# Wider token-id scratch rows, bounds-checked weight and bias loads in place of conditional ones, and renumbered SBUF blocks in a routed pair-weight kernel

A Trainium2 kernel in raw Bass, reviewed for correctness before it was run.

## The reference

~~~python
import numpy as np
import jax
import jax.numpy as jnp
def _softmax(x, axis=-1):
    return jax.nn.softmax(x, axis=axis)
def _gelu(x):
    return jax.nn.gelu(x, approximate=True)
def _silu(x):
    return jax.nn.silu(x)
def _sigmoid(x):
    return jax.nn.sigmoid(x)
def _layernorm(x, axis=-1, eps=1e-05):
    m = jnp.mean(x, axis=axis, keepdims=True)
    v = jnp.var(x, axis=axis, keepdims=True)
    return (x - m) / jnp.sqrt(v + eps)
def _scatter_add(tgt, idx, src, axis=0):
    return tgt.at[idx].add(src)
def _segment_sum(src, seg, n):
    return jax.ops.segment_sum(src, seg, n)
kernel_name = 'mk_seq_preln_d1_jaxref_r2_728c2d'
def setup_inputs(seed: int=0):
    np.random.seed(seed)
    _w = jnp.asarray
    def _L0_attn_setup():
        import jax, jax.numpy as jnp
        import numpy as np
        FP32_EPS = 1.1920929e-07
        def rms_norm(x):
            return x * jax.lax.rsqrt(jnp.mean(x * x, axis=-1, keepdims=True) + FP32_EPS)
        key = jax.random.key(seed)
        k1, k2, k3, k4 = jax.random.split(key, 4)
        n_embd, n_qkv = (512, 512)
        B, T = (4, 4096)
        def casted_init(k, out_f, in_f):
            s = 3.0 ** 0.5 * in_f ** (-0.5)
            return jax.random.uniform(k, (out_f, in_f), jnp.float32, -s, s)
        return {'x': jax.random.normal(k1, (B, T, n_embd), jnp.float32), 'w_qkv': casted_init(k2, 3 * n_qkv, n_embd), 'w_swiglu': casted_init(k3, 2 * n_embd, n_qkv), 'w_out': casted_init(k4, n_embd, n_embd)}
    _L0_attn_in = _L0_attn_setup()
    def _L0_ffn_setup():
        import jax, jax.numpy as jnp
        import numpy as np
        E = 8
        K = 2
        B, S, H = (4, 1024, 512)
        key = jax.random.key(seed)
        k1, k2, k3 = jax.random.split(key, 3)
        hidden_states = jax.random.normal(k1, (B, S, H), dtype=jnp.float32)
        weight = jax.random.normal(k2, (E, H, H), dtype=jnp.float32) * 0.02
        bias = jnp.zeros((E, H), dtype=jnp.float32)
        router_weight = jax.random.normal(k3, (E, H), dtype=jnp.float32) * 0.01
        router_bias = jnp.zeros((E,), dtype=jnp.float32)
        return {'hidden_states': hidden_states, 'weight': weight, 'bias': bias, 'router_weight': router_weight, 'router_bias': router_bias}
    _L0_ffn_in = _L0_ffn_setup()
    _d = {'L0_attn_x': _L0_attn_in['x'], 'L0_attn_w_qkv': _L0_attn_in['w_qkv'], 'L0_attn_w_swiglu': _L0_attn_in['w_swiglu'], 'L0_attn_w_out': _L0_attn_in['w_out'], 'L0_ffn_weight': _L0_ffn_in['weight'], 'L0_ffn_bias': _L0_ffn_in['bias'], 'L0_ffn_router_weight': _L0_ffn_in['router_weight'], 'L0_ffn_router_bias': _L0_ffn_in['router_bias']}
    _x0 = _d['L0_attn_x']
    _d['L0_attn_x'] = jax.random.normal(jax.random.fold_in(jax.random.key(seed), 1), (8, 1024, 512), dtype=_x0.dtype)
    del _x0
    return _d
def reference(L0_attn_x, L0_attn_w_qkv, L0_attn_w_swiglu, L0_attn_w_out, L0_ffn_weight, L0_ffn_bias, L0_ffn_router_weight, L0_ffn_router_bias):
    def _L0_attn_ref(x, w_qkv, w_swiglu, w_out):
        import jax, jax.numpy as jnp
        import numpy as np
        FP32_EPS = 1.1920929e-07
        def rms_norm(x):
            return x * jax.lax.rsqrt(jnp.mean(x * x, axis=-1, keepdims=True) + FP32_EPS)
        qkv = jnp.einsum('btd,ed->bte', rms_norm(x), w_qkv)
        q, k, v = jnp.split(qkv, 3, axis=-1)
        q = rms_norm(q)
        k = rms_norm(k)
        w = jnp.exp(k)
        kv = w * v
        w = jnp.cumsum(w, axis=1)
        kv = jnp.cumsum(kv, axis=1)
        y = kv / (w + 1e-06)
        y = jax.nn.sigmoid(q) * y
        uv = jnp.einsum('bte,fe->btf', y, w_swiglu)
        u, g = jnp.split(uv, 2, axis=-1)
        return x + jnp.einsum('btd,ed->bte', u * jax.nn.silu(g), w_out)
    def _L0_ffn_ref(hidden_states, weight, bias, router_weight, router_bias):
        import jax, jax.numpy as jnp
        import numpy as np
        E = 8
        K = 2
        B, S, H = (4, 1024, 512)
        b, s, h = hidden_states.shape
        flat = hidden_states.reshape(b * s, h)
        logits = flat @ router_weight.T + router_bias
        scores = jax.nn.softmax(logits, axis=-1)
        _, topk_idx = jax.lax.top_k(scores, K)
        y = jnp.einsum('th,ehk->tek', flat, weight) + bias[None]
        sel = jnp.take_along_axis(y, topk_idx[:, :, None], axis=1)
        out = sel.sum(axis=1).reshape(b, s, h)
        return out
    x = L0_attn_x
    x = x + _L0_attn_ref(_layernorm(x, axis=-1), L0_attn_w_qkv, L0_attn_w_swiglu, L0_attn_w_out)
    x = x + _L0_ffn_ref(_layernorm(x, axis=-1), L0_ffn_weight, L0_ffn_bias, L0_ffn_router_weight, L0_ffn_router_bias)
    return x
_drawn_inputs = setup_inputs
def setup_inputs(seed=0):
    import zlib
    import numpy as np
    out = dict(_drawn_inputs(seed))
    spreads = {'L0_ffn_bias': (0.0, 0.1), 'L0_ffn_router_bias': (0.0, 0.1)}
    factors = {'L0_attn_w_qkv': 2.906}
    for name, (base, spread) in spreads.items():
        noise = np.random.default_rng([zlib.crc32(name.encode()), seed]).standard_normal(out[name].shape)
        drawn = base * np.exp(spread * noise) if base else spread * noise
        out[name] = jnp.asarray(drawn.astype(out[name].dtype))
    for name, factor in factors.items():
        out[name] = (out[name] * factor).astype(out[name].dtype)
    return out
~~~

## The kernel before

This version passed the check below.

Parts that the change does not touch are left out, as marked.

~~~python
import numpy as np
import concourse.bass as bass
from concourse import mybir
from contextlib import ExitStack
T = 64
H = 512
E = 8
NP = E * (E - 1) // 2
PAIRS = [(a, b) for a in range(E) for b in range(a + 1, E)]
FIRST = [0] + [sum(E - 1 - c for c in range(a + 1)) for a in range(E - 1)]
BLK = 8
EARLY = 20
LATE = T + NP - 1 - EARLY
STRIDE = 10240
ROW = 528
LN_EPS = 1e-05
RMS_EPS = 1.1920929e-07
Q1 = 1.0 + RMS_EPS
Q0 = LN_EPS * RMS_EPS
MAGIC = 12582912.0
HALF = 0.5 - 1.0 / 256.0
NSR = 8
def build_program(nc, x, xt, wq, wk, wv, wu, wg, wo, wm, bm, wr, br, consts, out):
    f32, f32r = mybir.dt.float32, mybir.dt.float32r
    bf16, u32, i32 = mybir.dt.bfloat16, mybir.dt.uint32, mybir.dt.int32
    ALU = mybir.AluOpType
    ACT = mybir.ActivationFunctionType
    AX = mybir.AxisListType
    NB = T // BLK
    NJ = EARLY + LATE
    Z = T - 1
    EB = NB - 3
    ET = BLK * (EB + 1)
    UNITS = [(a, b, k) for a, b in PAIRS for k in range(4)]
    NU = len(UNITS)
# ... lines 36 to 38 left out
    wmv = wm.rearrange("e (k p) n -> e p k n", p=128)
    slots = [wk, wv, wq, wg, wu, wo]
    x1d = nc.dram_tensor("x1_scratch", [T * 128, ROW], f32).ap()
    x1v = x1d.rearrange("(t p) h -> t p h", p=128)
    pwd = nc.dram_tensor("pair_weights", [NP + 1, 128, 4096], f32).ap()
    pbd = nc.dram_tensor("pair_biases", [NP + 1, H], f32).ap()
    ixd = nc.dram_tensor("token_scratch", [NP * STRIDE, 1], i32).ap()
    ixr = ixd.rearrange("(r c) o -> r (c o)", c=128)
    ctx = ExitStack()
    with ctx:
        def sb(name, shape, dt=f32):
            return ctx.enter_context(nc.sbuf_tensor(name, shape, dt))
        def sem(name):
            return ctx.enter_context(nc.semaphore(name))
        R = sb("R", [128, E * 4096], f32r)
        F = sb("F", [128, 8 * 512], f32r)
        B = sb("B", [128, 28 * 512 + 32])
        def blk(n, m=1):
            at = n * 512 + (32 if n >= 18 else 0)
            return B[:, at:at + m * 512]
        Rf, Ff = R[:, :].bitcast(f32), F[:, :].bitcast(f32)
        X = [blk(0), blk(1), blk(2)]
        WT, KVT, EQT, DD = blk(4), blk(5), blk(6), blk(7)
        XT = [blk(3), sb("XTB", [128, 512])[:, :]]
        CW, CKV, TH_, S1 = blk(8), blk(9), blk(10), blk(11)
        XX = [blk(12 + n) for n in range(4)]
        X1R = [B[:, 16 * 512 + n * ROW:16 * 512 + (n + 1) * ROW] for n in range(2)]
        X1 = [b_[:, 0:512] for b_ in X1R]
        X2 = [blk(18), blk(19)]
        ST = [blk(20, 4), blk(24, 4)]
        UA = blk(20, 4)
        UB = [blk(24), blk(25)]
        SU = [blk(26), blk(27)]
        tab = sb("tab", [128, 3 * NJ + 256])
        idx = tab[:, 0:NJ].bitcast(u32)
        tc, tw = [tab[0:1, (1 + n) * NJ:(2 + n) * NJ].bitcast(i32) for n in range(2)]
        idi = tab[0:LATE, 3 * NJ:3 * NJ + 128].bitcast(i32)
        idf = tab[0:LATE, 3 * NJ + 128:3 * NJ + 256]
        XGA = sb("XGA", [128, 2 * ROW])
        zt = XGA[:, 0:448].bitcast(i32)
        XG = [XGA[:, n * ROW:(n + 1) * ROW] for n in range(2)]
        XG += [B[:, 20 * 512 + 32 + n * ROW:20 * 512 + 32 + (n + 1) * ROW] for n in range(5)]
        XG += [B[:, 12 * 512 + n * ROW:12 * 512 + (n + 1) * ROW] for n in range(3)]
        NXG = len(XG)
        XN = [blk(26), blk(27)]
        YO = [CW, CKV, S1, TH_]
        def fr(n):
            return F[:, n * 512:(n + 1) * 512], Ff[:, n * 512:(n + 1) * 512]
        def w3(slot, part, k, lo=0, n=512):
            at = slot * 4096 + part * 2048 + k * 512 + lo
            return R[:, at:at + n]
        ident = sb("ident", [128, 128])
        one = sb("one", [128, 1])
        ones = one[:, 0:1].broadcast_to([128, 128])
        wrs = sb("wrs", [128, 4, E])
        wrr = sb("wrr", [128, 4, 2 * E], f32r)
        wrf = wrr[:, :, :].bitcast(f32)
        brc = sb("brc", [2 * E, 1])
        LT = sb("LT", [2 * E, 128])
        revf = sb("revf", [128, E])
        seg = sb("seg", [128, NP * BLK], bf16)
        tok = sb("tok", [128, T], i32)
        trib = sb("trib", [128, 128], bf16)
        oneb = sb("oneb", [128, 128], bf16)
        q80 = sb("q80", [128, NP], bf16)
        qrow = sb("qrow", [128, NP])
        qnum = sb("qnum", [128, NP])
        jcol = sb("jcol", [128, 1])
        rc = sb("rc", [1, 4], i32)
        mh = sb("mh", [128, 2])
        hinv = sb("hinv", [128, 1])
# ... lines 110 to 125 left out
        L = sb("L", [128, E, 2 * BLK])
# ... lines 127 to 129 left out
        PM = sb("PM", [128, NP * BLK], bf16)
        INC = sb("INC", [128, NP * BLK], bf16)
        CAR = sb("CAR", [128, NP], bf16)
# ... lines 133 to 137 left out
        pK, pV, pQ, pG, pU, pO, pX, pH = [
            ctx.enter_context(nc.psum_tensor(n, [128, 512], f32))
            for n in ["pK", "pV", "pQ", "pG", "pU", "pO", "pX", "pH"]]
        TA = [pG, pU]
        YB = [pK, pV, pQ]
# ... lines 143 to 151 left out
        SETUP = 7
# ... lines 153 to 174 left out
        MEAN = [pG, pU, pO]
# ... lines 176 to 182 left out
        RM_I = [BLK * b + BLK - 1 + 7 for b in range(NB - 1)]
        RM_I[EB] -= 1
        TT_I, IT_I = RM_I[EB] + 4, RM_I[EB] + 5
        RM_J, TT_J, IT_J = 8, 11, 16
        NEAR = IT_J
        def sync_program(e):
# ... lines 189 to 192 left out
            def load_xt(i):
                if i >= 2:
                    e.wait_ge(s["xl"], i - 1)
                e.dma_start(XT[i % 2], xt[i]).then_inc(dxt[i % 2], 16)
            def load_w(c):
                src = slots[c].rearrange("(k p) n -> p k n", p=128)
                if c < 3:
                    for k in range(4):
                        e.dma_start(raw(c, k), src[:, k, :]).then_inc(dw[c][k], 16)
                else:
                    e.wait_ge(s[f"lo{c - 3}"], 4)
                    e.dma_start(home[c].rearrange("p (k n) -> p k n", k=4), src).then_inc(dw[c], 16)
            def load_consts():
                e.wait_ge(s["setup"], SETUP)
                for n in range(5):
                    e.dma_start(ixd.rearrange("(n p j) o -> n p (j o)", n=5, p=128)[n], zt).then_inc(dix0, 16)
                for o, i_ in ((wrs[:, :, :], wr.rearrange("(k p) e -> p k e", p=128)),
                              (brc[0:E, :], br.rearrange("(e a) -> e a", a=1)),
                              (trib[:, :], consts["tri"]), (oneb[:, :], consts["oneb"]), (revf[:, :], consts["rev"]),
                              (seg[:, :], consts["seg"]), (tok[:, :], consts["tok"]), (q80[:, :], consts["q80"]),
                              (qrow[:, :], consts["qrow"]), (qnum[:, :], consts["qnum"]), (jcol[:, :], consts["jcol"])):
                    e.dma_start(o, i_).then_inc(dconst[1], 16)
            def store(i):
                e.wait_ge(s["x1"], i + 1)
                e.wait_ge(s["x2n"], i + 1)
                e.dma_start(x1v[i], X1R[i % 2]).then_inc(dx1st[i % 2], 16)
            def pair_bias_load():
                e.wait_ge(s["lo4"], 4)
                for a in range(E - 1):
                    n = E - 1 - a
                    e.dma_start(SU[0][FIRST[a]:FIRST[a] + n, :],
                                bm[a:a + 1, :].broadcast_to([n, H])).then_inc(dpbl, 16)
                    e.dma_start(SU[1][FIRST[a]:FIRST[a] + n, :], bm[a + 1:E, :]).then_inc(dpbl, 16)
            def pair_bias_store():
                e.wait_ge(s["pb"], 1)
                e.dma_start(pbd[0:NP, :], SU[0][0:NP, :]).then_inc(dpbs, 16)
            def unit_load(u):
                a, b, k = UNITS[u]
# ... lines 231 to 239 left out
            def unit_store(u):
                a, b, k = UNITS[u]
                e.wait_ge(s["ul"], u + 1)
                at = 6 * 4096 + (u % 4) * 1024
                e.dma_start(pwd[u // 4].rearrange("p (s k n) -> p s k n", s=2, k=4)[:, :, k, :],
                            Rf[:, at:at + 1024].rearrange("p (s n) -> p s n", s=2)).then_inc(dust[u % 4], 16)
            def load_run(r):
                slot = (6 + r) % 8
                code = e.value_load(rc[0:1, r:r + 1], min_val=0, max_val=2 * NP - 1)
                e.dma_start(Rf[:, slot * 4096:(slot + 1) * 4096],
                            pwd[bass.ds(code >> 1, 1), :, :].rearrange("o p n -> p (o n)"),
                            cond=code & 1, max_dma_last_dim=2048).then_inc(drun[r // 2], 16)
                e.dma_start(blk((slot + 2) % 8), pbd[bass.ds(code >> 1, 1), :].broadcast_to([128, H]),
                            cond=code & 1).then_inc(drun[r // 2], 16)
            def load_pair(t):
                if t == 4:
                    e.wait_ge(s["MM"], 4)
                if 2 <= t < 8:
                    e.wait_ge(s[("Km", "Vm", "Qm", "Gm", "Um", "Om")[t - 2]], T)
                if t >= 8:
                    e.wait_ge(s["MM"], t - 7)
                    e.wait_ge(s["xb"], t - 7)
                code = e.value_load(tc[0:1, t:t + 1], min_val=0, max_val=NP * 16 - 1)
                slot, new, pair = code & 7, (code >> 3) & 1, code >> 4
                e.dma_start(Rf[:, bass.ds(slot * 4096, 4096)],
                            pwd[bass.ds(pair, 1), :, :].rearrange("o p n -> p (o n)"),
                            cond=new, max_dma_last_dim=2048).then_inc(dwb[(t - 2) % 8], 16)
                if t < 8:
                    for name in ((), ("xl",), ("kv", "TW"), ("TKV",), ("TQ",), ("yl",))[t - 2]:
                        e.wait_ge(s[name], T)
                e.dma_start(B[:, bass.ds(((slot + 2) & 7) * 512, 512)], pbd[bass.ds(pair, 1), :].broadcast_to([128, H]),
                            cond=new).then_inc(dwb[(t - 2) % 8], 16)
            load_xt(0)
            load_w(0)
            load_x(0)
            load_w(1)
            load_xt(1)
            load_x(1)
# ... lines 278 to 282 left out
            for i in range(T):
                if i + 3 < T:
                    load_x(i + 3)
                if i + 2 < T:
                    load_xt(i + 2)
                if i == 0:
                    load_consts()
                if i >= 2:
                    store(i - 2)
                if i == 2:
                    pair_bias_load()
                for u in units(i - 2):
                    unit_store(u)
                if i == 3:
# ... lines 297 to 325 left out
        def pool_program(p):
            def pool_x(i):
# ... lines 328 to 332 left out
                p.wait_ge(s["pr"], i + 1)
                p.tensor_scalar(r1[:, r:r + 1], pr[:, r, 0:1], 1.0, None, ALU.add).then_inc(s["r1"], 1)
                p.wait_ge(s["r1"], i + 1)
                if i >= 4:
# ... lines 337 to 339 left out
            def rms(i, j):
# ... lines 341 to 346 left out
                if j:
                    p.wait_ge(s["rr1"], i + 1)
                    if i >= NSR:
                        p.wait_ge(s["expq"], i - NSR + 1)
                    p.tensor_scalar(nq[:, r:r + 1], sr[:, r, 1:2], -1.0, None, ALU.mult).then_inc(s["nq"], 1)
            def yl(i):
                p.wait_ge(s["yh"], i + 1)
                if i:
                    p.wait_ge(s["Um"], i)
                p.tensor_tensor(fr(3)[0], DD, fr(2)[1], ALU.subtract).then_inc(s["yl"], 1)
            def x2n(i):
                r = i % NSR
# ... lines 359 to 381 left out
                p.wait_ge(s["uh"], u + 1)
                p.tensor_tensor(lo, SU[u % 2], hi.bitcast(f32), ALU.subtract).then_inc(s["ul"], 1)
            def place(t):
                if t % BLK == 0:
                    p.wait_ge(s["rt"], placed[t // BLK])
                if t == 0:
                    p.wait_ge(dix0, 80)
                    p.wait_ge(dconst[1], 176)
                p.indirect_dma_start(ixd, bass.IndirectOffsetOnAxis(ap=pot[:, t:t + 1], axis=0),
                                     tok[:, t:t + 1], None).then_inc(dscat[t // (ET)], 16)
            def read_ids(late):
                lo, nj = (ET, LATE) if late else (0, EARLY)
                hi = T if late else ET
                p.wait_ge(dscat[late], 16 * (hi - lo))
                p.wait_ge(s["rt"], rows_made[late])
                p.indirect_dma_start(idi[0:nj, :], None, ixr,
                                     bass.IndirectOffsetOnAxis(ap=rowi[0:nj, 0:1], axis=0)).then_inc(did[late], 16)
            def gather(J):
                if J == 0:
                    p.wait_ge(s["rt"], ids_made[0])
                    for t in (ET - 2, ET - 1):
                        p.wait_ge(dx1st[t % 2], nth(t, 2))
                if J == 2:
# ... lines 405 to 414 left out
                p.indirect_dma_start(XG[J % NXG], None, x1d[0:have, :], bass.IndirectOffsetOnAxis(ap=idx[:, J:J + 1], axis=0),
                                     bounds_check=have - 1, oob_is_err=False).then_inc(dg[J % NXG], 16)
            def scatter(J):
                p.wait_ge(s["ya"], J + 1)
                p.indirect_dma_start(od, bass.IndirectOffsetOnAxis(ap=idx[:, J:J + 1], axis=0), YO[J % 4], None,
                                     bounds_check=T * 128 - 1, oob_is_err=False).then_inc(dout[J % 4], 16)
            def split_lo(c):
                for k in range(4):
                    p.wait_ge(s["whi"], 4 * c + k + 1)
                    p.tensor_tensor(w3(c, 1, k), raw(c, k), w3(c, 0, k).bitcast(f32), ALU.subtract).then_inc(s[f"lo{c}"], 1)
            p.wait_ge(s["setup"], SETUP)
            pool_x(0)
            sent = 0
            for i in range(T):
# ... lines 429 to 451 left out
                for b in range(NB - 1):
                    if i > RM_I[b]:
                        for _ in range(4):
                            if sent < BLK * (b + 1):
                                place(sent)
                                sent += 1
                if i == TT_I:
                    read_ids(0)
                if i >= Z - 3:
                    gather(2 * (i - Z + 3))
                    gather(2 * (i - Z + 3) + 1)
            yl(Z)
            x2n(Z - 1)
            gather(8)
            scatter(0)
            scatter(1)
            x2n(Z)
            gather(9)
            asked_ids, asked = False, NXG
            for J in range(3, NJ):
                scatter(J - 1)
                for _ in range(4):
# ... lines 474 to 484 left out
        def scalar_program(a):
# ... lines 486 to 498 left out
            def xh(i):
                a.wait_ge(dxt[i % 2], nth(i, 2))
                if i:
                    a.wait_ge(s["Qm"], i)
                a.activation(fr(0)[0], XT[i % 2], ACT.Copy).then_inc(s["xh"], 1)
            def sq(i, j):
                r = i % NSR
# ... lines 506 to 516 left out
            def expk(i):
                r = i % NSR
                a.wait_ge(s["rr0"], i + 1)
                if i:
                    a.wait_ge(s["TW"], i)
                    a.wait_ge(s["kv"], i)
                a.activation(WT, pK[:, :], ACT.Exp, scale=sr[:, r, 0:1]).then_inc(s["expk"], 1)
            def expq(i):
                r = i % NSR
                a.wait_ge(s["nq"], i + 1)
                if i:
                    a.wait_ge(s["TQ"], i)
                a.activation(EQT, pQ[:, :], ACT.Exp, scale=nq[:, r:r + 1]).then_inc(s["expq"], 1)
            def yh(i):
                a.wait_ge(s["y"], i + 1)
                if i:
                    a.wait_ge(s["Um"], i)
                a.activation(fr(2)[0], DD, ACT.Copy).then_inc(s["yh"], 1)
            def th(i):
                a.wait_ge(s["Gm"], i + 1)
# ... lines 537 to 550 left out
            def lt(i):
                a.wait_ge(s["LG"], i + 1)
                if i:
                    a.wait_ge(s["LTT"], i)
                a.activation(LT[:, :], pX[0:2 * E, 0:128], ACT.Identity, bias=brc[:, 0:1]).then_inc(s["lt"], 1)
            def gh(J):
                a.wait_ge(s["GT"], J + 1)
# ... lines 558 to 641 left out
        def vector_program(v):
# ... lines 643 to 663 left out
            def xl(i):
                v.wait_ge(s["xh"], i + 1)
                if i:
                    v.wait_ge(s["Qm"], i)
                v.tensor_tensor(fr(1)[0], XT[i % 2], fr(0)[1], ALU.subtract).then_inc(s["xl"], 1)
            def kv(i):
                v.wait_ge(s["expk"], i + 1)
# ... lines 671 to 694 left out
            def y_chain(i):
# ... lines 696 to 701 left out
                v.wait_ge(s["den"], i + 1)
                v.reciprocal(DD, DD).then_inc(s["rec"], 1)
                v.wait_ge(s["rec"], i + 1)
                v.wait_ge(s["sckv"], i + 1)
                v.tensor_tensor(DD, DD, CKV, ALU.mult).then_inc(s["y"], 1)
            def gate(i):
                v.wait_ge(s["th"], i + 1)
# ... lines 709 to 720 left out
            def x1(i):
# ... lines 722 to 733 left out
                v.tensor_scalar(nm2[:, r:r + 1], mv2[:, r, 0:1], -1.0, None, ALU.mult)
                v.tensor_scalar(a2[:, r:r + 1], mv2[:, r, 1:2], LN_EPS, None, ALU.add).then_inc(s["ln"], 1)
            def x2l(i):
                v.wait_ge(s["x2t"], i + 1)
# ... lines 738 to 752 left out
                                ALU.subtract).then_inc(s["gl"], 1)
            def bias_at(J):
                if J == 0:
                    v.wait_ge(s["rt"], tab_done[0])
                if J == EARLY:
                    v.wait_ge(s["rt"], tab_done[1])
                return ((v.value_load(tw[0:1, J:J + 1], min_val=0, max_val=7) + 2) & 7) * 512
            def xb(J, at):
                if J in (0, 4):
                    v.wait_ge(drun[J // 4], 64)
                if J >= 2:
                    v.wait_ge(dwb[(J - 2) % 8], 2 * nth(J - 2, 8))
                v.wait_ge(s["xn"], J + 1)
                x1_ = XG[J % NXG][:, 0:512]
                v.tensor_tensor(x1_, x1_, B[:, bass.ds(at, 512)], ALU.add).then_inc(s["xb"], 1)
            def ya(J):
                v.wait_ge(s["MM"], J + 1)
# ... lines 770 to 780 left out
            def route(b):
                n, m = BLK, E * BLK
                o = b % 2 * BLK
                def en(ap):
                    return ap.rearrange("p (e t) -> p e t", t=n)
                LL = L[:, :, o:o + n]
                t1, M1, L2, M2 = [rtmp[:, k * m:(k + 1) * m] for k in range(4)]
                mx, k1 = M2[:, 0:n], M2[:, n:2 * n]
                revb = revf[:, :].unsqueeze(2).broadcast_to([128, E, n])
                v.wait_ge(s["lg"], BLK * (b + 1))
                if b == 0:
                    v.wait_ge(dconst[1], 176)
# ... lines 793 to 830 left out
                at = rtmp[:, 0:NP * n]
                v.tensor_tensor(at, pX[:, 288:288 + NP * n], PM[:, :], ALU.mult).then_inc(s["rt"], 1)
                yield
                if b in (EB, NB - 1):
                    ready()
                    v.tensor_copy(cnt[:, :], pX[:, 160:160 + NP]).then_inc(s["rt"], 1)
                    yield
                ready()
# ... lines 839 to 841 left out
                ready()
                v.tensor_reduce(row, en(at).rearrange("p q t -> p t q"), AX.X, ALU.add).then_inc(s["rt"], 1)
                yield
                ready()
                v.tensor_copy(pot[:, b * n:(b + 1) * n], row).then_inc(s["rt"], 1)
                yield
            def slots_of(q4, c):
                ready()
                v.tensor_scalar(c, runq[:, :], 0.125, 1.0 / 16 - 0.5, ALU.mult, ALU.add).then_inc(s["rt"], 1)
                yield
                ready()
                v.tensor_scalar(c, c, MAGIC, MAGIC, ALU.add, ALU.subtract).then_inc(s["rt"], 1)
                yield
                ready()
                v.scalar_tensor_tensor(out=q4[:, 2, :], in0=c, scalar=-8.0, in1=runq[:, :],
                                       op0=ALU.mult, op1=ALU.add).then_inc(s["rt"], 1)
                yield
                ready()
                v.scalar_tensor_tensor(out=q4[:, 1, :], in0=qnum[:, :], scalar=16.0, in1=q4[:, 2, :],
                                       op0=ALU.mult, op1=ALU.add).then_inc(s["rt"], 1)
                yield
            def table(late):
                f, end, beg, c, ge, gb, hold = [rtmp[:, k * 32:k * 32 + NP] for k in range(7)]
                col, c4 = rtmp[:, 224:225], rtmp[:, 225:229]
                q4 = qq[:, :].rearrange("p (a q) -> p a q", a=3)
                o4 = INC[:, 0:8 * NP].bitcast(f32).rearrange("p (a q) -> p a q", a=4)
                ise, place_ = early[:, 2:2 + NP], hold
# ... lines 869 to 871 left out
                now = slice(j0, j0 + nj)
                def of(ap):
                    return ap.unsqueeze(2).broadcast_to([128, NP, NP])
                def other(ap):
                    return ap.unsqueeze(1).broadcast_to([128, NP, NP])
                ready()
# ... lines 878 to 880 left out
                if late:
# ... lines 882 to 885 left out
                    ready()
                    v.tensor_scalar(f, f, 1.0, None, ALU.max).then_inc(s["rt"], 1)
                    yield
                    ready()
                    v.tensor_reduce(col, f, AX.X, ALU.add).then_inc(s["rt"], 1)
                    yield
                    ready()
# ... lines 893 to 900 left out
                    v.tensor_reduce(end, before, AX.X, ALU.add).then_inc(s["rt"], 1)
                    yield
                else:
                    ready()
                    v.tensor_scalar(f, f, MAGIC, MAGIC, ALU.add, ALU.subtract).then_inc(s["rt"], 1)
                    yield
                    v.wait_ge(dix0, 80)
                    ready()
                    v.scalar_tensor_tensor(out=c, in0=f, scalar=32.0, in1=qnum[:, :],
                                           op0=ALU.mult, op1=ALU.subtract).then_inc(s["rt"], 1)
                    yield
                    ready()
                    v.tensor_tensor(before, other(c), of(c), ALU.is_ge).then_inc(s["rt"], 1)
# ... lines 914 to 926 left out
                if late:
                    ready()
                    v.tensor_tensor(q4[:, 0, :], qrow[:, :], beg, ALU.subtract).then_inc(s["rt"], 1)
                    yield
                else:
                    ready()
                    v.tensor_scalar(c, beg, -1.0, float(EARLY), ALU.mult, ALU.add).then_inc(s["rt"], 1)
                    yield
                    ready()
# ... lines 936 to 938 left out
                    ready()
                    v.tensor_scalar(ise, tkn[:, :], 0.0, None, ALU.is_gt).then_inc(s["rt"], 1)
                    yield
                    ready()
                    v.tensor_reduce(nrun, ise, AX.X, ALU.add).then_inc(s["rt"], 1)
                    yield
                    ready()
                    v.tensor_scalar(runq[:, :], place_, 5.0, None, ALU.add).then_inc(s["rt"], 1)
                    yield
                    ready()
                    v.tensor_scalar(ge, place_, 2.5, None, ALU.is_le).then_inc(s["rt"], 1)
                    yield
                    ready()
# ... lines 952 to 958 left out
                    ready()
                    v.tensor_tensor(ge, ge, ise, ALU.mult).then_inc(s["rt"], 1)
                    yield
                    ready()
                    v.tensor_tensor(newq[:, :], ise, ge, ALU.subtract).then_inc(s["rt"], 1)
                    yield
                    ready()
                    v.scalar_tensor_tensor(out=ge, in0=qnum[:, :], scalar=0.5, in1=ge,
                                           op0=ALU.add, op1=ALU.mult).then_inc(s["rt"], 1)
                    yield
                    ready()
                    v.tensor_scalar(c, place_, -1.0, jcol[:, 0:1], ALU.add, ALU.is_equal).then_inc(s["rt"], 1)
                    yield
                    ready()
                    v.scalar_tensor_tensor(out=ge, in0=ge, scalar=2.0, in1=c,
                                           op0=ALU.mult, op1=ALU.mult).then_inc(s["rt"], 1)
                    yield
                    ready()
                    v.tensor_reduce(rtmp[:, 232:233], ge, AX.X, ALU.add).then_inc(s["rt"], 1)
                    yield
                    ready()
                    v.tensor_tensor(q4[:, 0, :], qrow[:, :], beg, ALU.subtract).then_inc(s["rt"], 1)
                    yield
                    yield from slots_of(q4, c)
                ready()
                v.tensor_scalar(ge, end, jcol[:, 0:1], None, ALU.is_le).then_inc(s["rt"], 1)
                yield
                ready()
# ... lines 987 to 997 left out
                ready()
                v.tensor_reduce(c4, o4, AX.X, ALU.add).then_inc(s["rt"], 1)
                yield
                ready()
                v.tensor_tensor(rowi[:, :], c4[:, 0:1], jcol[:, :], ALU.add).then_inc(s["rt"], 1)
                yield
                ready()
                v.scalar_tensor_tensor(out=col, in0=c4[:, 3:4], scalar=8.0, in1=c4[:, 1:2],
                                       op0=ALU.mult, op1=ALU.add).then_inc(s["rt"], 1)
                yield "rows"
                ready()
                v.wait_ge(s["TT"], 1 + late)
                v.tensor_copy(tc[:, now], pX[0:1, 288:288 + nj]).then_inc(s["rt"], 1)
                yield
                ready()
                v.tensor_copy(tw[:, now], pX[0:1, 384:384 + nj]).then_inc(s["rt"], 1)
                if not late:
                    yield
                    ready()
                    v.tensor_copy(rc[:, :], pX[0:1, 480:484]).then_inc(s["rt"], 1)
                yield "table"
                ready()
                v.wait_ge(did[late], 16)
                v.tensor_copy(idf[0:nj, :], idi[0:nj, :]).then_inc(s["rt"], 1)
                yield "ids"
                ready()
                v.wait_ge(s["IT"], 1 + late)
                v.tensor_copy(idx[:, now], pX[:, 288:288 + nj]).then_inc(s["rt"], 1)
                yield
                if not late:
                    ready()
                    v.tensor_scalar(gone, nrun, -8.0, 0.0, ALU.add, ALU.max).then_inc(s["rt"], 1)
                    yield
                    ready()
                    v.tensor_scalar(c, place_, gone, None, ALU.is_gt).then_inc(s["rt"], 1)
                    yield
                    ready()
# ... lines 1035 to 1042 left out
                    ready()
                    v.tensor_tensor(ge, place_, c, ALU.subtract).then_inc(s["rt"], 1)
                    yield
                    ready()
                    v.tensor_tensor(ge, ge, ise, ALU.mult).then_inc(s["rt"], 1)
                    yield
                    ready()
# ... lines 1050 to 1056 left out
                    ready()
                    v.tensor_scalar(tkn[:, :], tkn[:, :], MAGIC, None, ALU.add).then_inc(s["rt"], 1)
                    yield
                    ready()
# ... lines 1061 to 1069 left out
            def next_block():
                yield from route(EB + 1)
            v.memset(brc[:, :], 0.0).then_inc(s["setup"], 1)
            v.memset(mh[:, :], -0.5).then_inc(s["setup"], 1)
            v.memset(CAR[:, :], 0.0).then_inc(s["setup"], 1)
            v.memset(one[:, :], 1.0).then_inc(s["setup"], 1)
            v.memset(zt, T * 128).then_inc(s["setup"], 1)
            v.memset(avg, 1.0 / H).then_inc(s["setup"], 1)
            v.memset(hinv[:, :], 1.0 / H).then_inc(s["setup"], 1)
            xl(0)
            stat(0)
# ... lines 1081 to 1207 left out
        def tensor_program(pe):
# ... lines 1209 to 1212 left out
            def column_mean(c):
                if c == 0:
                    pe.wait_ge(s["setup"], SETUP)
                for k in range(4):
                    pe.wait_ge(dw[c][k], 16)
                    ins = pe.matmul(MEAN[c][:, :], avg, raw(c, k), start=(k == 0), stop=(k == 3))
                ins.then_inc(s["mean"], 1)
            def token_mm(bank, slot, hi, lo, first=False):
                for k in range(4):
                    if first:
                        pe.wait_ge(s[f"lo{slot}"], k + 1)
                    th, tl = hi[:, k * 128:(k + 1) * 128], lo[:, k * 128:(k + 1) * 128]
                    pe.matmul(bank[:, :], th, w3(slot, 0, k), start=(k == 0), stop=False)
# ... lines 1226 to 1228 left out
            def qkv(i):
                pe.wait_ge(s["xl"], i + 1)
                for label, bank, slot, war in (("Km", pK, 0, "scw"), ("Vm", pV, 1, "sckv"), ("Qm", pQ, 2, "den")):
                    if i:
                        pe.wait_ge(s[war], i)
                    token_mm(bank, slot, fr(0)[0], fr(1)[0], i == 0).then_inc(s[label], 1)
                    if i == 0 and slot == 0:
                        column_mean(2)
# ... lines 1237 to 1240 left out
            def pe_w(i):
                pe.wait_ge(s["expk"], i + 1)
                if i == 0:
                    pe.wait_ge(dconst[0], 16)
                transposes(pK, WT).then_inc(s["TW"], 1)
            def pe_kv(i):
                pe.wait_ge(s["kv"], i + 1)
                transposes(pV, KVT).then_inc(s["TKV"], 1)
            def pe_q(i):
                pe.wait_ge(s["expq"], i + 1)
                transposes(pQ, EQT).then_inc(s["TQ"], 1)
            def gm(i):
                pe.wait_ge(s["yl"], i + 1)
# ... lines 1254 to 1299 left out
            def pe_lt(i):
                pe.wait_ge(s["lt"], i + 1)
                pe.transpose(pX[:, 256:256 + 2 * E], LT[:, :], ident[0:2 * E, 0:2 * E]).then_inc(s["LTT"], 1)
            def ranks(b):
                n = BLK
# ... lines 1305 to 1315 left out
                pe.matmul(rk, oneb[:, :], INC[:, :], start=False, stop=True).then_inc(s["RM"], 1)
            def rows(late):
                nj = LATE if late else EARLY
                pe.wait_ge(s["rt"], rows_made[late])
                pe.transpose(pX[0:1, 288:288 + nj], rtmp[0:nj, 224:225], ident[0:nj, 0:nj])
                if not late:
                    pe.transpose(pX[0:1, 480:484], rtmp[0:4, 232:233], ident[0:4, 0:4])
                pe.transpose(pX[0:1, 384:384 + nj], rtmp[0:nj, 227:228], ident[0:nj, 0:nj]).then_inc(s["TT"], 1)
            def ids(late):
                nj = LATE if late else EARLY
                pe.wait_ge(s["rt"], ids_made[late] - 1)
                pe.transpose(pX[:, 288:288 + nj], idf[0:nj, :], ident[0:nj, 0:nj]).then_inc(s["IT"], 1)
            def gt(J):
                pe.wait_ge(s["xn"], J + 1)
# ... lines 1330 to 1335 left out
                transposes(TA[J % 2], XN[J % 2]).then_inc(s["GT"], 1)
            def mm(J):
                if J == 0:
                    pe.wait_ge(s["rt"], tab_done[0])
                if J == EARLY:
                    pe.wait_ge(s["rt"], tab_done[1])
                at = pe.value_load(tw[0:1, J:J + 1], min_val=0, max_val=7) * 4096
                hi, lo = HL(J)
                bank = YB[J % 3]
                if J in (0, 4):
                    pe.wait_ge(drun[J // 4], 64)
                if J >= 2:
                    pe.wait_ge(dwb[(J - 2) % 8], 2 * nth(J - 2, 8))
                if J < 3:
                    pe.wait_ge(s[("scw", "sckv", "den")[J]], T)
# ... lines 1351 to 1450 left out
def kernel(**inputs):
# ... lines 1452 to 1455 left out
    def give(name, a):
        a = np.ascontiguousarray(a)
        arrays[name] = a
        aps[name] = nc.dram_tensor(name, a.shape, mybir.dt.from_np(a.dtype), kind="ExternalInput").ap()
# ... lines 1460 to 1464 left out
    q = np.arange(NP, dtype=np.float32)
    seg = np.ones((128, NP, BLK), np.float32)
    seg[:, :, 0] = 0
    consts = {
        "ident": give("c_ident", np.eye(128, dtype=np.float32)),
        "tri": give("c_tri", ((ar[:, None] < ar[None, :]).astype(np.float32) - 1).astype(bf)),
        "oneb": give("c_one", np.ones((128, 128), bf)),
        "rev": give("c_rev", np.tile(np.arange(E, 0, -1, dtype=np.float32), (128, 1))),
        "seg": give("c_seg", seg.reshape(128, NP * BLK).astype(bf)),
        "tok": give("c_tok", (ar[:, None] + 128 * np.arange(T)[None, :]).astype(np.int32)),
        "q80": give("c_q80", np.tile(STRIDE // 128 * q, (128, 1)).astype(bf)),
        "qrow": give("c_qrow", np.tile(STRIDE // 128 * q, (128, 1))),
        "qnum": give("c_qnum", np.tile(q, (128, 1))),
        "jcol": give("c_jcol", ar[:, None].astype(np.float32)),
    }
    x = give("in_x", inputs["L0_attn_x"])
    xt = give("in_xt", np.asarray(inputs["L0_attn_x"]).reshape(T, 128, 4, 128).transpose(0, 3, 2, 1).reshape(T, 128, H))
    wq, wk, wv = [give(f"in_w{n}", wqkv[i * H:(i + 1) * H].T) for i, n in enumerate("qkv")]
    wu, wg = [give(f"in_w{n}", wsw[i * H:(i + 1) * H].T) for i, n in enumerate("ug")]
    wo = give("in_wo", np.asarray(inputs["L0_attn_w_out"]).T)
# ... lines 1485 to 1488 left out
    out = nc.dram_tensor("out_0_dram", (8, 1024, H), mybir.dt.float32, kind="ExternalOutput").ap()
# ... lines 1490 to 1493 left out
~~~

## The change

Each token id now occupies a 32-byte row of the DRAM scratch, so the placing scatter moves eight words per partition and the id readback picks the first word of each row. The scratch fill is split into forty DMAs spread over the early trips. The routing table now carries the pair number and the weight offset directly. A load that is not needed gets a pair number past the end of the DRAM tensor, and the DMA's bounds check skips it. The 512-column blocks are renumbered so that a bias offset is the weight offset shifted right by three.

~~~diff
--- before.py
+++ after.py
@@ -12,15 +12,18 @@
 EARLY = 20
 LATE = T + NP - 1 - EARLY
 STRIDE = 10240
 ROW = 528
+WIDE = 8
+FILLS = 5 * WIDE
 LN_EPS = 1e-05
 RMS_EPS = 1.1920929e-07
 Q1 = 1.0 + RMS_EPS
 Q0 = LN_EPS * RMS_EPS
 MAGIC = 12582912.0
 HALF = 0.5 - 1.0 / 256.0
 NSR = 8
+SKIP = 64.0
 def build_program(nc, x, xt, wq, wk, wv, wu, wg, wo, wm, bm, wr, br, consts, out):
     f32, f32r = mybir.dt.float32, mybir.dt.float32r
     bf16, u32, i32 = mybir.dt.bfloat16, mybir.dt.uint32, mybir.dt.int32
     ALU = mybir.AluOpType
@@ -41,9 +44,9 @@
     x1d = nc.dram_tensor("x1_scratch", [T * 128, ROW], f32).ap()
     x1v = x1d.rearrange("(t p) h -> t p h", p=128)
     pwd = nc.dram_tensor("pair_weights", [NP + 1, 128, 4096], f32).ap()
     pbd = nc.dram_tensor("pair_biases", [NP + 1, H], f32).ap()
-    ixd = nc.dram_tensor("token_scratch", [NP * STRIDE, 1], i32).ap()
+    ixd = nc.dram_tensor("token_scratch", [NP * STRIDE, WIDE], i32).ap()
     ixr = ixd.rearrange("(r c) o -> r (c o)", c=128)
     ctx = ExitStack()
     with ctx:
         def sb(name, shape, dt=f32):
@@ -56,11 +59,11 @@
         def blk(n, m=1):
             at = n * 512 + (32 if n >= 18 else 0)
             return B[:, at:at + m * 512]
         Rf, Ff = R[:, :].bitcast(f32), F[:, :].bitcast(f32)
-        X = [blk(0), blk(1), blk(2)]
-        WT, KVT, EQT, DD = blk(4), blk(5), blk(6), blk(7)
-        XT = [blk(3), sb("XTB", [128, 512])[:, :]]
+        X = [blk(6), blk(7), blk(0)]
+        WT, KVT, EQT, DD = blk(2), blk(3), blk(4), blk(5)
+        XT = [blk(1), sb("XTB", [128, 512])[:, :]]
         CW, CKV, TH_, S1 = blk(8), blk(9), blk(10), blk(11)
         XX = [blk(12 + n) for n in range(4)]
         X1R = [B[:, 16 * 512 + n * ROW:16 * 512 + (n + 1) * ROW] for n in range(2)]
         X1 = [b_[:, 0:512] for b_ in X1R]
@@ -68,15 +71,15 @@
         ST = [blk(20, 4), blk(24, 4)]
         UA = blk(20, 4)
         UB = [blk(24), blk(25)]
         SU = [blk(26), blk(27)]
-        tab = sb("tab", [128, 3 * NJ + 256])
+        tab = sb("tab", [128, 3 * NJ + 128])
         idx = tab[:, 0:NJ].bitcast(u32)
         tc, tw = [tab[0:1, (1 + n) * NJ:(2 + n) * NJ].bitcast(i32) for n in range(2)]
-        idi = tab[0:LATE, 3 * NJ:3 * NJ + 128].bitcast(i32)
-        idf = tab[0:LATE, 3 * NJ + 128:3 * NJ + 256]
+        idf = tab[0:LATE, 3 * NJ:3 * NJ + 128]
         XGA = sb("XGA", [128, 2 * ROW])
         zt = XGA[:, 0:448].bitcast(i32)
+        idi = [XGA[0:EARLY, 0:128 * WIDE].bitcast(i32), blk(18, 2)[0:LATE, :].bitcast(i32)]
         XG = [XGA[:, n * ROW:(n + 1) * ROW] for n in range(2)]
         XG += [B[:, 20 * 512 + 32 + n * ROW:20 * 512 + 32 + (n + 1) * ROW] for n in range(5)]
         XG += [B[:, 12 * 512 + n * ROW:12 * 512 + (n + 1) * ROW] for n in range(3)]
         NXG = len(XG)
@@ -96,9 +99,9 @@
         brc = sb("brc", [2 * E, 1])
         LT = sb("LT", [2 * E, 128])
         revf = sb("revf", [128, E])
         seg = sb("seg", [128, NP * BLK], bf16)
-        tok = sb("tok", [128, T], i32)
+        tok = sb("tok", [128, T + WIDE - 1], i32)
         trib = sb("trib", [128, 128], bf16)
         oneb = sb("oneb", [128, 128], bf16)
         q80 = sb("q80", [128, NP], bf16)
         qrow = sb("qrow", [128, NP])
@@ -202,17 +205,18 @@
                 else:
                     e.wait_ge(s[f"lo{c - 3}"], 4)
                     e.dma_start(home[c].rearrange("p (k n) -> p k n", k=4), src).then_inc(dw[c], 16)
             def load_consts():
-                e.wait_ge(s["setup"], SETUP)
-                for n in range(5):
-                    e.dma_start(ixd.rearrange("(n p j) o -> n p (j o)", n=5, p=128)[n], zt).then_inc(dix0, 16)
                 for o, i_ in ((wrs[:, :, :], wr.rearrange("(k p) e -> p k e", p=128)),
                               (brc[0:E, :], br.rearrange("(e a) -> e a", a=1)),
                               (trib[:, :], consts["tri"]), (oneb[:, :], consts["oneb"]), (revf[:, :], consts["rev"]),
                               (seg[:, :], consts["seg"]), (tok[:, :], consts["tok"]), (q80[:, :], consts["q80"]),
                               (qrow[:, :], consts["qrow"]), (qnum[:, :], consts["qnum"]), (jcol[:, :], consts["jcol"])):
                     e.dma_start(o, i_).then_inc(dconst[1], 16)
+            def fill(n):
+                if n == 0:
+                    e.wait_ge(s["setup"], SETUP)
+                e.dma_start(ixd.rearrange("(n p j) o -> n p (j o)", n=FILLS, p=128)[n], zt).then_inc(dix0, 16)
             def store(i):
                 e.wait_ge(s["x1"], i + 1)
                 e.wait_ge(s["x2n"], i + 1)
                 e.dma_start(x1v[i], X1R[i % 2]).then_inc(dx1st[i % 2], 16)
@@ -244,32 +248,31 @@
                 e.dma_start(pwd[u // 4].rearrange("p (s k n) -> p s k n", s=2, k=4)[:, :, k, :],
                             Rf[:, at:at + 1024].rearrange("p (s n) -> p s n", s=2)).then_inc(dust[u % 4], 16)
             def load_run(r):
                 slot = (6 + r) % 8
-                code = e.value_load(rc[0:1, r:r + 1], min_val=0, max_val=2 * NP - 1)
+                pair = e.value_load(rc[0:1, r:r + 1])
                 e.dma_start(Rf[:, slot * 4096:(slot + 1) * 4096],
-                            pwd[bass.ds(code >> 1, 1), :, :].rearrange("o p n -> p (o n)"),
-                            cond=code & 1, max_dma_last_dim=2048).then_inc(drun[r // 2], 16)
-                e.dma_start(blk((slot + 2) % 8), pbd[bass.ds(code >> 1, 1), :].broadcast_to([128, H]),
-                            cond=code & 1).then_inc(drun[r // 2], 16)
+                            pwd[bass.ds(pair, 1), :, :].rearrange("o p n -> p (o n)"),
+                            bounds_check="skip_entire_dma", max_dma_last_dim=2048).then_inc(drun[r // 2], 16)
+                e.dma_start(blk(slot), pbd[bass.ds(pair, 1), :].broadcast_to([128, H]),
+                            bounds_check="skip_entire_dma").then_inc(drun[r // 2], 16)
             def load_pair(t):
                 if t == 4:
                     e.wait_ge(s["MM"], 4)
                 if 2 <= t < 8:
                     e.wait_ge(s[("Km", "Vm", "Qm", "Gm", "Um", "Om")[t - 2]], T)
                 if t >= 8:
                     e.wait_ge(s["MM"], t - 7)
                     e.wait_ge(s["xb"], t - 7)
-                code = e.value_load(tc[0:1, t:t + 1], min_val=0, max_val=NP * 16 - 1)
-                slot, new, pair = code & 7, (code >> 3) & 1, code >> 4
-                e.dma_start(Rf[:, bass.ds(slot * 4096, 4096)],
+                pair, at = e.value_load(tc[0:1, t:t + 1]), e.value_load(tw[0:1, t:t + 1])
+                e.dma_start(Rf[:, bass.ds(at, 4096)],
                             pwd[bass.ds(pair, 1), :, :].rearrange("o p n -> p (o n)"),
-                            cond=new, max_dma_last_dim=2048).then_inc(dwb[(t - 2) % 8], 16)
+                            bounds_check="skip_entire_dma", max_dma_last_dim=2048).then_inc(dwb[(t - 2) % 8], 16)
                 if t < 8:
                     for name in ((), ("xl",), ("kv", "TW"), ("TKV",), ("TQ",), ("yl",))[t - 2]:
                         e.wait_ge(s[name], T)
-                e.dma_start(B[:, bass.ds(((slot + 2) & 7) * 512, 512)], pbd[bass.ds(pair, 1), :].broadcast_to([128, H]),
-                            cond=new).then_inc(dwb[(t - 2) % 8], 16)
+                e.dma_start(B[:, bass.ds(at >> 3, 512)], pbd[bass.ds(pair, 1), :].broadcast_to([128, H]),
+                            bounds_check="skip_entire_dma").then_inc(dwb[(t - 2) % 8], 16)
             load_xt(0)
             load_w(0)
             load_x(0)
             load_w(1)
@@ -286,8 +289,11 @@
                 if i + 2 < T:
                     load_xt(i + 2)
                 if i == 0:
                     load_consts()
+                for n in range(4 * i - 4, 4 * i):
+                    if 0 <= n < FILLS:
+                        fill(n)
                 if i >= 2:
                     store(i - 2)
                 if i == 2:
                     pair_bias_load()
@@ -384,18 +390,18 @@
             def place(t):
                 if t % BLK == 0:
                     p.wait_ge(s["rt"], placed[t // BLK])
                 if t == 0:
-                    p.wait_ge(dix0, 80)
+                    p.wait_ge(dix0, 16 * FILLS)
                     p.wait_ge(dconst[1], 176)
                 p.indirect_dma_start(ixd, bass.IndirectOffsetOnAxis(ap=pot[:, t:t + 1], axis=0),
-                                     tok[:, t:t + 1], None).then_inc(dscat[t // (ET)], 16)
+                                     tok[:, t:t + WIDE], None).then_inc(dscat[t // (ET)], 16)
             def read_ids(late):
                 lo, nj = (ET, LATE) if late else (0, EARLY)
                 hi = T if late else ET
                 p.wait_ge(dscat[late], 16 * (hi - lo))
                 p.wait_ge(s["rt"], rows_made[late])
-                p.indirect_dma_start(idi[0:nj, :], None, ixr,
+                p.indirect_dma_start(idi[late], None, ixr,
                                      bass.IndirectOffsetOnAxis(ap=rowi[0:nj, 0:1], axis=0)).then_inc(did[late], 16)
             def gather(J):
                 if J == 0:
                     p.wait_ge(s["rt"], ids_made[0])
@@ -459,8 +465,12 @@
                     read_ids(0)
                 if i >= Z - 3:
                     gather(2 * (i - Z + 3))
                     gather(2 * (i - Z + 3) + 1)
+                if i == Z:
+                    while sent < BLK * (NB - 1):
+                        place(sent)
+                        sent += 1
             yl(Z)
             x2n(Z - 1)
             gather(8)
             scatter(0)
@@ -755,9 +765,9 @@
                 if J == 0:
                     v.wait_ge(s["rt"], tab_done[0])
                 if J == EARLY:
                     v.wait_ge(s["rt"], tab_done[1])
-                return ((v.value_load(tw[0:1, J:J + 1], min_val=0, max_val=7) + 2) & 7) * 512
+                return v.value_load(tw[0:1, J:J + 1]) >> 3
             def xb(J, at):
                 if J in (0, 4):
                     v.wait_ge(drun[J // 4], 64)
                 if J >= 2:
@@ -852,14 +862,14 @@
                 ready()
                 v.tensor_scalar(c, c, MAGIC, MAGIC, ALU.add, ALU.subtract).then_inc(s["rt"], 1)
                 yield
                 ready()
-                v.scalar_tensor_tensor(out=q4[:, 2, :], in0=c, scalar=-8.0, in1=runq[:, :],
+                v.scalar_tensor_tensor(out=c, in0=c, scalar=-8.0, in1=runq[:, :],
                                        op0=ALU.mult, op1=ALU.add).then_inc(s["rt"], 1)
                 yield
                 ready()
-                v.scalar_tensor_tensor(out=q4[:, 1, :], in0=qnum[:, :], scalar=16.0, in1=q4[:, 2, :],
-                                       op0=ALU.mult, op1=ALU.add).then_inc(s["rt"], 1)
+                v.tensor_scalar(q4[:, 2, :], c, 4096.0, None, ALU.mult)
+                v.tensor_scalar(q4[:, 1, :], qnum[:, :], SKIP, None, ALU.add).then_inc(s["rt"], 1)
                 yield
             def table(late):
                 f, end, beg, c, ge, gb, hold = [rtmp[:, k * 32:k * 32 + NP] for k in range(7)]
                 col, c4 = rtmp[:, 224:225], rtmp[:, 225:229]
@@ -903,9 +913,9 @@
                 else:
                     ready()
                     v.tensor_scalar(f, f, MAGIC, MAGIC, ALU.add, ALU.subtract).then_inc(s["rt"], 1)
                     yield
-                    v.wait_ge(dix0, 80)
+                    v.wait_ge(dix0, 16 * FILLS)
                     ready()
                     v.scalar_tensor_tensor(out=c, in0=f, scalar=32.0, in1=qnum[:, :],
                                            op0=ALU.mult, op1=ALU.subtract).then_inc(s["rt"], 1)
                     yield
@@ -962,17 +972,16 @@
                     ready()
                     v.tensor_tensor(newq[:, :], ise, ge, ALU.subtract).then_inc(s["rt"], 1)
                     yield
                     ready()
-                    v.scalar_tensor_tensor(out=ge, in0=qnum[:, :], scalar=0.5, in1=ge,
+                    v.scalar_tensor_tensor(out=ge, in0=qnum[:, :], scalar=-SKIP, in1=ge,
                                            op0=ALU.add, op1=ALU.mult).then_inc(s["rt"], 1)
                     yield
                     ready()
                     v.tensor_scalar(c, place_, -1.0, jcol[:, 0:1], ALU.add, ALU.is_equal).then_inc(s["rt"], 1)
                     yield
                     ready()
-                    v.scalar_tensor_tensor(out=ge, in0=ge, scalar=2.0, in1=c,
-                                           op0=ALU.mult, op1=ALU.mult).then_inc(s["rt"], 1)
+                    v.tensor_tensor(ge, ge, c, ALU.mult).then_inc(s["rt"], 1)
                     yield
                     ready()
                     v.tensor_reduce(rtmp[:, 232:233], ge, AX.X, ALU.add).then_inc(s["rt"], 1)
                     yield
@@ -1001,9 +1010,9 @@
                 ready()
                 v.tensor_tensor(rowi[:, :], c4[:, 0:1], jcol[:, :], ALU.add).then_inc(s["rt"], 1)
                 yield
                 ready()
-                v.scalar_tensor_tensor(out=col, in0=c4[:, 3:4], scalar=8.0, in1=c4[:, 1:2],
+                v.scalar_tensor_tensor(out=col, in0=c4[:, 3:4], scalar=-SKIP, in1=c4[:, 1:2],
                                        op0=ALU.mult, op1=ALU.add).then_inc(s["rt"], 1)
                 yield "rows"
                 ready()
                 v.wait_ge(s["TT"], 1 + late)
@@ -1013,13 +1022,13 @@
                 v.tensor_copy(tw[:, now], pX[0:1, 384:384 + nj]).then_inc(s["rt"], 1)
                 if not late:
                     yield
                     ready()
-                    v.tensor_copy(rc[:, :], pX[0:1, 480:484]).then_inc(s["rt"], 1)
+                    v.tensor_scalar(rc[:, :], pX[0:1, 480:484], SKIP, None, ALU.add).then_inc(s["rt"], 1)
                 yield "table"
                 ready()
                 v.wait_ge(did[late], 16)
-                v.tensor_copy(idf[0:nj, :], idi[0:nj, :]).then_inc(s["rt"], 1)
+                v.tensor_copy(idf[0:nj, :], idi[late].rearrange("p (c o) -> p c o", o=WIDE)[:, :, 0]).then_inc(s["rt"], 1)
                 yield "ids"
                 ready()
                 v.wait_ge(s["IT"], 1 + late)
                 v.tensor_copy(idx[:, now], pX[:, 288:288 + nj]).then_inc(s["rt"], 1)
@@ -1338,9 +1347,9 @@
                 if J == 0:
                     pe.wait_ge(s["rt"], tab_done[0])
                 if J == EARLY:
                     pe.wait_ge(s["rt"], tab_done[1])
-                at = pe.value_load(tw[0:1, J:J + 1], min_val=0, max_val=7) * 4096
+                at = pe.value_load(tw[0:1, J:J + 1], min_val=0, max_val=7 * 4096)
                 hi, lo = HL(J)
                 bank = YB[J % 3]
                 if J in (0, 4):
                     pe.wait_ge(drun[J // 4], 64)
@@ -1470,9 +1479,9 @@
         "tri": give("c_tri", ((ar[:, None] < ar[None, :]).astype(np.float32) - 1).astype(bf)),
         "oneb": give("c_one", np.ones((128, 128), bf)),
         "rev": give("c_rev", np.tile(np.arange(E, 0, -1, dtype=np.float32), (128, 1))),
         "seg": give("c_seg", seg.reshape(128, NP * BLK).astype(bf)),
-        "tok": give("c_tok", (ar[:, None] + 128 * np.arange(T)[None, :]).astype(np.int32)),
+        "tok": give("c_tok", (ar[:, None] + 128 * np.arange(T + WIDE - 1)[None, :]).astype(np.int32)),
         "q80": give("c_q80", np.tile(STRIDE // 128 * q, (128, 1)).astype(bf)),
         "qrow": give("c_qrow", np.tile(STRIDE // 128 * q, (128, 1))),
         "qnum": give("c_qnum", np.tile(q, (128, 1))),
         "jcol": give("c_jcol", ar[:, None].astype(np.float32)),
~~~

## The check

The check is the build for the chip, then a run in the instruction-level simulator with its race detector on. The run must end, and the outputs must be finite and agree with the reference within bounds. The ways it can end:

A. it passes
B. a data race: two accesses to the same memory (SBUF, PSUM or DRAM) that nothing orders, a PSUM bank conflict among them
C. a semaphore race: a wait that different increments can meet, or an increment or clear that is not ordered with a wait and can change what the wait sees
D. deadlock or hang: instructions wait on each other for ever, whether the build finds the cycle, the simulator stops, or the run times out
E. NaN or inf turns up in an output or on the way
F. wrong values: finite, but they differ from the reference by more than the check allows
G. a read of memory that was never written or still holds another tile's data, or an access out of bounds
H. the build refuses the kernel: no space, an operand or instruction that the hardware rules do not allow, or a check of the builder such as low-precision accumulation
I. the chip stops the program with an error

## The review, before the run

**Scratch shape and fill.** `ixd` holds 28·10240·8 = 2,293,760 words. Forty fills of [128, 448] move exactly that, with j = 56 and 56·8 = 448. Fills 0–39 go out in trips 1–10. `place(0)` first runs at trip 15 and waits `16 * FILLS` = 640. The vector wait is changed to the same number. Safe.

**The wait taken out of `load_consts`.** The vector engine memsets all of `brc`, and a constant DMA then writes `brc[0:E]`. The explicit setup wait is gone. At i = 0, however, `load_xt(2)` runs first and waits `s["xl"]` ≥ 1. `xl(0)` follows the memsets in vector program order. The kernel already relies on a later increment covering an earlier vector op (`nm2` before `a2`). Ordered. `fill(0)` keeps its own setup wait for `zt`.

**Reuse of XGA.** `zt`, `idi[0]`, `XG[0]` and `XG[1]` overlap.
- The fills finish before `place(0)`, and `read_ids(0)` follows it on the Pool queue.
- `gather(0)` waits `ids_made[0]`, which comes after the vector read of `idi[0]`.
- `gather(1)` is behind `gather(0)` in the same program.

Safe.

**Late ids in `blk(18, 2)`.** This is X2. `read_ids(1)` waits `rows_made[1]`, which follows route(7) and its wait for all 64 logits. Every X2 reader must be done by then. XG, XN, YO and the bias blocks lie elsewhere. [71, 1024] fits.

**Scatter and readback.** `tok` has 71 columns, and the largest slice is 63:71. Column 0 of each row is the id, and `[:, :, 0]` picks it. Unplaced rows keep the value 8192. Safe.

**Block renumbering.** Every phase-one block among 0–7 moved by −2 mod 8: X to 6, 7, 0; XT[0] to 1; WT, KVT, EQT, DD to 2–5. The bias block moved from slot+2 to slot. Slot 2 still lands on WT, slot 5 on DD, and runs 6, 7, 0, 1 on X and XT[0]. The waits listed in `load_pair` still match.

**Encoding.**
- `tc` = qnum + 64 − 64·new, so 0–27 loads and 64–91 is past 29 rows.
- `rc` is (qnum − 64)·valid + 64.
- `tw` is slot·4096, at most 28672, and 28672 + 4096 = 32768 is the end of R.

All are small exact integers in fp32. A tile that belongs to no run would now encode pair 0 and load it, where it used to skip. The early table always fills: 48 blocks over 28 pairs give at least 21 full tiles. The late table raises every count to one and sums into `col`, apparently to give out the remainder; that line is not shown.

**Counts.** `slots_of` still makes four `rt` increments and four yields, because the extra `q4[:, 2, :]` write rides on the next op's increment. The `ge` rewrite is one for one. The `rt` thresholds stay valid.

**Extra placing at trip Z.** `sent` is 52 there. Tokens 52–55 belong to block 6, whose wait was taken at 48, so no new wait appears. `dscat[1]` still totals 256.

**Least trust.** `bounds_check="skip_entire_dma"` must still raise the semaphore by 16. `dwb`, waited at `2 * nth(J - 2, 8)`, and `drun`, waited at 64, would otherwise hang. A skipped load must also not count as a write to the slot that PE is reading. Next is `v.value_load(...) >> 3` with no bounds, feeding a dynamic slice of B on the vector engine, while PE keeps its bounds. The builder might refuse that. Nothing shown contradicts either use.

Chances: A 64%, B 8%, C 2%, D 6%, E 1%, F 6%, G 4%, H 8%, I 1%.

Forecast: A

## The result

The version passed the check. It also gave the right result on a Trainium2 chip.

## Which parts matter

Each of these was run through the same check:

- the change without its part at lines 248 to 391 (from `code = e.value_load(rc[0:1, r:r + 1], min_val=0, max_val=2 * NP - 1)`) of the kernel before: deadlocked ("DeadlockException: Deadlock detected! / simulate(): machine quiescent with 5 timeline(s) still parked — deadlock: /   core 0 I-10160: parked on SemWait { wait: SyncWait { sync_type: semaphore, id: 151, ant_name: Some("s_rr0"), wait_mode: sem_ge_imm, wait_value: Some(17), wait_reg: None }, receive_overhead_ns: 4 }")
- the change without its part at lines 860 to 974 (from `v.scalar_tensor_tensor(out=q4[:, 1, :], in0=qnum[:, :], scalar=16.0, i`) of the kernel before: read memory that it had not written, or went out of bounds ("RuntimeError: Attempt to read data for sbuf tensor qq (id: 53) accessed memory that's uninitialized")

## Why

The version passed the check and gave the right result on a Trainium2 chip. The lines printed account for most of why it holds. The two runs with a part left out decide two of those places.

**Fill and placing.** The forty fills each raise `dix0` by 16, and both consumers wait `16 * FILLS` = 640. `for n in range(4 * i - 4, 4 * i):` issues fills 0–39 in trips 1–10. `RM_I[0]` is 14, so Pool reaches `place(0)` in trip 15.

The first run removes the lines that issue fills and restores `p.wait_ge(dix0, 80)`, the old loads and the one-word scatter, but `load_consts` no longer fills either. In code order, no DMA raises `dix0`, Pool stops in `place(0)` in trip 15, and later `expk(16)` is one wait that asks for `s["rr0"]` ≥ 17. The tool reported a wait on `s_rr0` with value 17 among five parked timelines. The likely chain is that `rr0` depends on Pool's later work. The lines that raise `rr0` are left out, so that link is inferred.

**Table columns.** The changed `slots_of` sends the slot number to `c`, then writes `q4[:, 2, :]` as `c` times 4096. The second run restores the old writer of `q4[:, 1, :]`, which reads `q4[:, 2, :]`. The line that used to fill that column now writes `c`, so nothing has written it. The tool names `qq`, which is what `q4` views. These edits in `slots_of` have to move together.

**Skip code.** `SKIP` is 64 and both DRAM tensors have `NP + 1` = 29 rows. A wanted load carries 0–27 and an unwanted one 64–91, so the bounds check separates them. A `SKIP` of 28 would have put pair 0's skip code on row 28, which is in range and is written by no store shown (not run).

**Skipped loads.** `dwb` is waited at `2 * nth(J - 2, 8)` and `drun` at 64, whether or not a load is skipped. The run ended with right values, so a skip that occurred cannot have starved those waits. How many loads were skipped is not shown.

**Block numbers.** `bass.ds(at >> 3, 512)` equals slot·512, which is `blk(slot)` for slots 0–7. The phase-one blocks among 0–7 moved, mod 8, by the same −2, so slot 2 still meets WT and the pair `("kv", "TW")` still guards it. Changing the offset without moving X, XT, WT, KVT, EQT and DD would have put bias loads on blocks guarded by the wrong semaphore (not run).

**Removed setup wait.** `load_xt(2)` runs before `load_consts()` and waits `s["xl"]` ≥ 1. The vector engine issues `xl(0)` after the memset of `brc`. The race detector reported nothing.

**Shared id buffers.** `idi[0]` shares `XGA` with `zt`, `XG[0]` and `XG[1]`. The full `dix0` wait precedes the readback, and `ids_made[0]` precedes `gather(0)`. `idi[1]` shares X2, and its readback waits `rows_made[1]`; that every X2 reader is done by then rests partly on lines left out, and the race detector reported nothing.

**Not settled.** A tile with no run would encode pair 0 and load it. The early table cannot have one, since 6144 tokens over 28 pairs give at least 21 full tiles. The late table's remainder lines are left out.

## On a chip

The chip run gave the right result, so what stays open is other inputs and timings. The Trainium skill's page "DMA: Bandwidth & Descriptors" says transfers under 512 bytes make the DMA engine read, modify and write. The 32-byte scratch rows are still below that size, and nothing shown measures their margin.

## The review in hindsight

The forecast of A was right. The steps that decided it were counts: forty fills against 640, four `rt` increments kept in `slots_of`, and the −2 shift of the phase-one blocks among 0–7 against the old slot+2 bias address.

The removed setup wait was closed through `load_xt(2)` and `xl(0)`. The race detector's silence agrees with that.

The place given least trust was `bounds_check="skip_entire_dma"`, on the grounds that a skipped load must still raise its semaphore. The pass answers this for whatever skips occurred. The unbounded `value_load(...) >> 3` in a dynamic slice was the second doubt, and the build accepted it.

One point stayed open in the review: whether a late tile can belong to no run. It was named as resting on a line that is not shown, and the pass does not prove it for every input.

## What to carry to other kernels

When a guard changes from a flag to an out-of-range index, check that every skip code lies past the end of each tensor it indexes, and that the waits fit whether a skipped transfer still raises its semaphore. When work moves to another place in the program, count the increments again against every wait on that semaphore; the run without the fill calls deadlocked. When an intermediate column changes its meaning, move its writer and all its readers together; the run with only part of that edit read memory that nothing had written.
